# A change to a kernel

A Trainium2 kernel in raw Bass. Each change is traced through the code before it is run; then its result is given, and at the end why.

## The inputs

The reference program's inputs, by name, type and shape:

~~~text
x: float32 [16, 64, 512]
ctx_4096: float32 [16, 64, 512]
pos_BxS2: int32 [16, 64]
mask_BxSxS2_ik0: int32 [16, 64, 64]
L0_attn_mask: int32 [512, 512]
L0_attn_weight: float32 [512, 512]
L0_attn_bias: float32 [512]
L0_xattn_Wq: float32 [512, 4096]
L0_xattn_Wk: float32 [512, 1024]
L0_xattn_Wv: float32 [512, 1024]
L0_xattn_Wo: float32 [4096, 512]
L0_ffn_A: float32 [4, 16, 512]
L0_ffn_B: float32 [4, 512, 16]
L0_ffn_Wr: float32 [4, 512]
~~~

## The kernel

This version passes the check below. Parts that the changes do not touch are left out, as marked.

~~~python
from contextlib import ExitStack
import numpy as np
import concourse.bass as bass
from concourse import mybir
F32 = mybir.dt.float32
F32R = mybir.dt.float32r
I32 = mybir.dt.int32
ALU = mybir.AluOpType
ACT = mybir.ActivationFunctionType
AX = mybir.AxisListType
P = 128
HALF = P // 2
BLK = 32
BANK = 512
HEADS, KV_HEADS, HEAD_DIM = 32, 8, 128
GROUP = HEADS // KV_HEADS
# ... lines 17 to 44 left out
def decoder_layer(nc, x, ctx_in, pos, smask, w_mask, w_attn, bias, wq, wk, wv, wo, lora_a, lora_b, w_router,
                  consts, out):
    B, S, E = x.shape
    TOK = B * S
    TILES = TOK // P
    CH = E // P
    UTOK = BANK
    UTILES = UTOK // P
    UB = UTOK // S
    PAIRS = KV_HEADS // 2
    PW = 2 * HEAD_DIM
    HW = GROUP * HEAD_DIM
    UNITS = TOK // UTOK
# ... lines 58 to 64 left out
    k_dram = nc.dram_tensor("k_scratch", (KV_HEADS, P, TOK), F32, kind="Internal").ap()
    v_dram = nc.dram_tensor("v_scratch", (KV_HEADS, P, TILES, HEAD_DIM), F32, kind="Internal").ap()
    with ExitStack() as stack:
# ... lines 68 to 71 left out
        bank = [stack.enter_context(nc.psum_tensor(f"bank{i}", [P, BANK], F32)) for i in range(8)]
        QK, SC, TR, WO = bank[0:2], bank[2:4], bank[4:6], bank[6:8]
        RING = [*WO, *QK]
        CTX_T = [*TR, *QK, *WO, *TR]
        W_T = [*TR, *WO]
        SMALL_T = TR
        LAST_OUT = RING
        FFN_X = SC
        FFN_MG = TR
        FFN_GT = RING[0:2]
        FFN_Y = [RING[2], RING[3], SC[0], SC[1], RING[0], TR[0], TR[1], RING[2]]
        with ExitStack() as shared:
            k_rot, late_f32 = (shared.enter_context(nc.sbuf_tensor(n, shape, F32)) for n, shape in (
                ("k_rot", [P, KV_HEADS, TOK]), ("late_f32", [P, 10 * BANK])))
        k_split = sb("k_split", [P, KV_HEADS, TOK], F32R)
# ... lines 87 to 91 left out
        xacc = sb("xacc", [P, TILES, E])
# ... lines 93 to 100 left out
        mid_hi = sb("mid_hi", [P, GROUP * UTOK], F32R)
# ... lines 102 to 106 left out
        raw = sb("raw", [P, TILES, E])
# ... lines 108 to 129 left out
        turned = sb("turned", [P, 2, BANK])
        pT = sb("pT", [P, 2, BANK])
        v_now = sb("v_now", [P, TILES, HEAD_DIM])
# ... lines 133 to 181 left out
        g_scale = sb("g_scale", [P, TILES])
        f_var = sb("f_var", [P, TILES])
        f_rstd = sb("f_rstd", [P, TILES])
# ... lines 185 to 188 left out
        d_ctx = [sem(f"d_ctx{i}") for i in range(TILES)]
        d_x = [sem(f"d_x{i}") for i in range(TILES)]
# ... lines 191 to 199 left out
        c11_added, t1_added = sem("c11_added"), sem("t1_added")
        qk_filled, qk_act, qk_dve = sem("qk_filled"), sem("qk_act"), sem("qk_dve")
# ... lines 202 to 204 left out
        wo_filled, x_added = sem("wo_filled"), sem("x_added")
        scores_ready, pT_ready = sem("scores_ready"), sem("pT_ready")
        o_filled, o_hi, o_lo = sem("o_filled"), sem("o_hi"), sem("o_lo")
# ... lines 208 to 218 left out
        s_turned, capped, maxed, max_moved, max_full, shift_done = (sem(n) for n in (
            "s_turned", "capped", "maxed", "max_moved", "max_full", "shift_done"))
# ... lines 221 to 225 left out
        TR_W = TILES
        TR_SETUP = TR_W + CH
        TR_STAGE1 = TR_SETUP + 4 * PAIRS
        QK_K = UNITS
        QK_Q = QK_K + KV_HEADS * UNITS
        ADDED_1 = TILES
        LAST = KV_HEADS * UNITS - 1
        def norm1_index(p):
            return 0 if isinstance(p, int) and p == 0 else 2 * p - 1
        def norm2_index(p):
            return 2 * PAIRS - 1 if isinstance(p, int) and p == PAIRS - 1 else 2 * p + 2
        def v_bank(v):
            return SC[v % 2][:, :].rearrange("p (t g d) -> p t g d", t=2, g=2)
        def late_v_stage(v):
            return raw[:, TILES - 4 + v, :]
        def v_stage(v):
            return turned[:, v % 2, :].rearrange("p (g t d) -> p t g d", t=2, g=2)
        def ring(t, n):
            return RING[(2 * t + n) % 4]
        def q_bank(u, t, h):
            if isinstance(u, int) and u == 1:
                return (*QK, *SC)[h]
            return ring(1 - t, h)
        def fast_count(g, j):
            return 2 * (g - FIRST_FAST) + j + 1
        FILLED = {1: (c11_filled, 4, 0), 2: (c11_filled, 4, 2), 6: (c21_filled, 6, 0), 7: (c21_filled, 6, 2),
                  4: (c21_filled, 6, 4), 5: (t1_filled, 4, 0), 3: (t1_filled, 4, 2)}
        def wait_filled(engine, i, g, j):
            done, per_group, place = FILLED[i]
            engine.wait_ge(done, per_group * (g - FIRST_FAST) + place + j + 1)
        SUM_PLACE = {7: 1, 5: 2, 6: 3, 3: 4}
        WEIGHT_PLACE = {1: 1, 2: 2, 4: 3, 7: 4, 6: 5, 5: 6, 3: 7}
# ... lines 258 to 264 stand in the diff
            return FIRST_PLACE[i] if is_first(g) else 7 * (g - FIRST_FAST) + WEIGHT_PLACE[i]
        def weight_sum(i, g):
            if is_first(g) and i in (7, 6, 3):
                return FIRST_SUM[{7: 7, 6: 6, 3: 5}[i]]
            return RAW_OF[i]
        def wait_summed(engine, i, g):
            engine.wait_ge(w_summed, 4 * (g - FIRST_FAST) + SUM_PLACE[i])
        def wait_rounded(engine, i, g):
            engine.wait_ge(w_rounded, weight_count(i, g))
        def wait_ready(engine, i, g):
            engine.wait_ge(w_ready, weight_count(i, g))
        def u_count(i, g, j):
            return 4 * (g - FIRST_FAST) + {6: 0, 7: 2}[i] + j + 1
        def t1_count(i, g, j):
            return 4 * (g - FIRST_FAST) + {5: 0, 3: 2}[i] + j + 1
        def o_bank(t, r, par):
            return TR[par] if r else ring(t, par)
        def o_rows(b):
            return b[:, :].rearrange("p (i h q) -> p i h q", i=2, h=GROUP)
        def o_view(m, r, par):
            v = m.rearrange("p h (r i par q) -> p r par i h q", r=2, i=2, par=2)
            return v[:, r, par]
        def use_parity(use):
            return use[1] % 2
# ... lines 289 to 292 left out
        def _(sp):
# ... lines 294 to 306 left out
            for n in range(TILES):
# ... lines 308 to 314 left out
            def store_v(p, v):
                sp.wait_ge(v_copied, 4 * p + v + 1)
                sp.dma_start(v_dram[bass.ds(2 * p, 2), :, 2 * v:2 * v + 2, :].rearrange("g p t d -> p g (t d)"),
                             turned[:, v % 2, :].rearrange("p (g n) -> p g n", g=2)).then_inc(d_stored[v % 2], 16)
            def next_wv(p):
                if isinstance(p, int) and p == 0:
# ... lines 321 to 339 left out
            for n in range(4, TILES):
# ... lines 341 to 364 left out
            sp.wait_ge(biased, TILES)
# ... lines 366 to 420 left out
            with sp.Fori(2, KV_HEADS - 2) as g:
                stage2(g)
            stage2(KV_HEADS - 2, last=True)
            for n in range(TILES):
                sp.wait_ge(f_added if n < UTILES else f_out, n % UTILES + 1)
                sp.dma_start(out_rows[n * P:(n + 1) * P, :], xacc[:, n, :]).then_inc(d_out, 16)
            sp.wait_ge(d_out, 16 * TILES)
        @block.tensor
        def _(pe):
# ... lines 430 to 437 left out
            def project_v(p, v, tiles=(0, 1), first=False):
                if 0 in tiles and (not isinstance(p, int) or 4 * p + v >= 2):
                    pe.wait_ge(v_copied, 4 * p + v - 1)
                for j in tiles:
                    tile = 2 * v + j
                    tok = slice(tile * P, (tile + 1) * P)
                    for c in range(CH):
                        if first and j == 0:
                            pe.wait_ge(wv0_split, c + 1)
                        m = mm3(SC[v % 2][:, j * PW:(j + 1) * PW], (ctxT_hi[:, c, tok], ctxT_lo[:, c, tok]),
# ... lines 448 to 463 left out
            for n in range(TILES):
                transpose_ctx(n)
            pe.wait_ge(tr_dve, TILES)
# ... lines 467 to 491 left out
            def project_k_tile(p, h, t, by_head=False):
                n, b = (2 * t + h, h) if by_head else (2 * h + t, t)
                pe.wait_ge(qk_dve, QK_K + 4 * p + n - 1)
# ... lines 495 to 505 left out
            def transpose_norm(p, second):
                for j in range(2):
                    k = 4 * p + 2 * second + j
                    pe.wait_ge(ln_out, 2 * (norm2_index(p) if second else norm1_index(p)) + j + 1)
                    pe.wait_ge(tr_dve, TR_W + j + 1 if isinstance(k, int) and k < 2 else TR_SETUP + k - 1)
                    transpose_tile(TR[j], (norm2 if second else norm1)[:, j, :]).then_inc(tr_filled, 1)
            def linear(p, j):
# ... lines 513 to 518 left out
                m.then_inc(wo_filled, 1)
# ... lines 520 to 557 left out
            def late_v(v):
                pe.wait_ge(shift_done, v - 1)
                for j in range(2):
                    tok = slice((2 * v + j) * P, (2 * v + j + 1) * P)
                    for c in range(CH):
                        m = mm3(TR[v % 2][:, j * PW:(j + 1) * PW], (ctxT_hi[:, c, tok], ctxT_lo[:, c, tok]),
# ... lines 564 to 574 left out
            def next_q(u, t, h, new_wq=None):
                if h < 2:
                    pe.wait_ge(x_added, ADDED_1 + UTILES * (u - 2) + h + 3)
                    pe.wait_ge(qk_dve, QK_Q + GROUP * u + h + 3)
# ... lines 579 to 581 left out
            def second_q(h):
                if h < 2:
                    pe.wait_ge(qk_dve, QK_Q + h + 1)
                else:
                    pe.wait_ge(s_turned, h - 1)
                project_q(1, 1, h)
            def scores(u, t):
                if not isinstance(u, int) or u > 0:
                    pe.wait_ge(s_turned, 2 * u)
                pe.wait_ge(rotated, QK_Q + GROUP * u + GROUP)
                for bp in range(UB // 2):
                    for par in range(2):
                        batch = 2 * bp + par
                        m = pe.matmul(SC[bp // 2][row_half(par), (bp % 2) * 256:(bp % 2 + 1) * 256],
# ... lines 596 to 599 left out
            def times_v(g, u, t, tiles_out=2):
                pe.wait_ge(d_v, 16 * g + 16)
                if tiles_out:
                    pe.wait_ge(x_added, ADDED_1 + UTILES * (u - 1) + tiles_out)
                for r in range(2):
                    pe.wait_ge(pT_ready, 2 * u + r + 1)
                    if r:
                        pe.wait_ge(v_copied, 4 * PAIRS)
                    for i in range(2):
                        for par in range(2):
                            cols = slice(i * 256, (i + 1) * 256)
                            m = pe.matmul(o_bank(t, r, par)[:, cols], v_now[row_half(par), t * UTILES + 2 * r + i, :],
                                          pT[row_half(par), r, cols], start=True, stop=True)
                    m.then_inc(o_filled, 1)
            def project_out(u, i, dst):
                w_hi, w_lo = (wq_hi, wq_lo) if isinstance(u, int) and u >= LAST - 1 else (wo_hi, wo_lo)
                pe.wait_ge(o_lo, 4 * u + 2 * (i // 2) + 2)
                tok = slice(i * P, (i + 1) * P)
                for h in range(GROUP):
                    m = mm3(dst[:, :], (oT_hi[:, h, tok], oT_lo[:, h, tok]),
                            (w_hi[:, h, :], w_lo[:, h, :]), h == 0, h == GROUP - 1)
                m.then_inc(wo_filled, 1)
            def output_tile(g, u, t, i):
                pe.wait_ge(wo_split, GROUP * (g + 1))
                if not isinstance(u, int) or u < LAST - 1:
                    pe.wait_ge(qk_dve, QK_Q + GROUP * (u + 2) + i + 1)
                project_out(u, i, ring(1 - t, i))
            def unit(u, t, g_out, new_wq=None, first=False):
                scores(u, t)
                times_v(g_out, u - 1, 1 - t, tiles_out=0 if first else 2)
# ... lines 630 to 633 left out
            for h in range(GROUP):
                if h < 2:
                    pe.wait_ge(qk_dve, QK_Q - 1 + h)
                else:
                    pe.wait_ge(x_added, ADDED_1 - 3 + h)
# ... lines 639 to 659 left out
            def m2(u, g):
                weights_of(2, g)
                for j in range(2):
                    pe.wait_ge(s_turned, 2 * u + j + 1)
                    multiply(2, j, SC[j])
            def odd_unit(g, last=False):
                u = 2 * g + 1
                pe.wait_ge(c11_added, fast_count(g + 1, 1))
                pe.wait_ge(x_added, ADDED_1 + UTILES * (u - 2) + 3)
                scores(u, 1)
                times_v(g, u - 1, 0, tiles_out=4)
                weights_of(6, g + 1)
                for j in range(2):
                    pe.wait_ge(m1_kept, fast_count(g + 1, j))
                    multiply(6, j, RING[2 + j], first=False, last=False)
                weights_of(7, g + 1)
                for j in range(2):
                    pe.wait_ge(u_kept, u_count(6, g + 1, j))
                    multiply(7, j, RING[2 + j], first=False, last=False)
                weights_of(4, g + 1)
                for j in range(2):
                    pe.wait_ge(u_kept, u_count(7, g + 1, j))
                    multiply(4, j, RING[2 + j], first=False)
                if last:
                    weights_of(5, g + 1)
                    pe.wait_ge(o_lo, 4 * u - 2)
                    for j in range(2):
                        multiply(5, j, RING[j], last=False)
                    weights_of(3, g + 1)
                    for j in range(2):
# ... lines 690 to 701 stand in the diff
                pe.wait_ge(qk_dve, QK_Q + GROUP * (u + 1) + 3)
                project_out(u - 1, 1, RING[2])
                pe.wait_ge(qk_dve, QK_Q + GROUP * (u + 1) + 4)
                project_out(u - 1, 2, RING[3])
                project_out(u - 1, 3, RING[1])
            def last_even_unit(g):
# ... lines 708 to 714 stand in the diff
                    project_out(u - 1, i, dst)
            def even_unit(g):
                u = 2 * g + 2
                scores(u, 0)
                times_v(g, u - 1, 1, tiles_out=3)
                weights_of(5, g + 1)
                for j in range(2):
                    pe.wait_ge(x_added, ADDED_1 + UTILES * (u - 2) + (4 if j else 1))
                    multiply(5, j, RING[j], last=False)
                weights_of(1, g + 2)
                pe.wait_ge(o_lo, 4 * u - 2)
                for j in range(2):
                    multiply(1, j, RING[2 + j], last=False)
                weights_of(3, g + 1)
                for j in range(2):
                    pe.wait_ge(t1_added, t1_count(5, g + 1, j))
                    multiply(3, j, RING[j], first=False)
                m2(u, g + 2)
                pe.wait_ge(t1_added, t1_count(3, g + 1, 0))
                project_out(u - 1, 0, RING[0])
                for j in range(2):
                    pe.wait_ge(c11_added, fast_count(g + 2, j))
                    project_out(u - 1, 1 + j, SC[j])
                pe.wait_ge(t1_added, t1_count(3, g + 1, 1))
                project_out(u - 1, 3, RING[1])
# ... lines 740 to 745 left out
            times_v(1, 3, 1)
# ... lines 747 to 751 left out
            for j in range(2):
                pe.wait_ge(qk_dve, QK_Q + GROUP * 5 + 3 + j)
                multiply(1, j, RING[2 + j], last=False)
            m2(4, FIRST_FAST)
            for i in range(2, UTILES):
                pe.wait_ge(x_added, ADDED_1 + UTILES * 3 + i - 1)
                project_out(3, i, RING[i - 2])
            with pe.Fori(2, KV_HEADS - 2) as g:
# ... lines 760 to 762 left out
            odd_unit(KV_HEADS - 2, last=True)
            pe.wait_ge(d_k, 16 * (KV_HEADS - 1))
            last_even_unit(KV_HEADS - 2)
            def ffn_transpose(*tiles):
                for n in tiles:
                    if n < 2:
                        pe.wait_ge(s_turned, 2 * LAST + 2)
                    pe.wait_ge(x_added, ADDED_1 + UTILES * (LAST - 1) + n + 1)
# ... lines 771 to 778 left out
                    j = n % UTILES
                    for c in range(CH):
                        m = pe.matmul(FFN_MG[n // UTILES][:, j * P:j * P + ER + EXPERTS],
                                      ffn_xT[:, j, c * P:(c + 1) * P], arT[:, c, :], start=(c == 0), stop=(c == CH - 1))
                    m.then_inc(f_mg, 1)
            def ffn_turn(t):
                pe.wait_ge(f_gated, t + 1)
                pe.wait_ge(x_added, ADDED_1 + UTILES * LAST + t + 1)
                for j in range(UTILES):
                    m = pe.transpose(FFN_GT[t][0:ER, j * P:(j + 1) * P], gated[:, j, :], ident)
                m.then_inc(f_gT, 1)
            def ffn_up(*tiles):
                for n in tiles:
                    pe.wait_ge(b_split, 2)
                    pe.wait_ge(f_gT_lo, n // 2 + 1)
                    if n < 2:
                        pe.wait_ge(x_added, ADDED_1 + UTILES * LAST + n + 3)
                    if n == TILES - 1:
                        pe.wait_ge(f_scaled, 1)
                    j = n % UTILES
                    cols = slice(j * P, (j + 1) * P)
                    pe.matmul(FFN_Y[n][:, :], gm_split[:, cols], b_twice, start=True, stop=False)
                    pe.matmul(FFN_Y[n][:, :], gm_split[:, cols], b_low_twice, start=False, stop=True).then_inc(f_y, 1)
            def last_out(i):
# ... lines 803 to 808 stand in the diff
            for i in range(UTILES):
                output_tile(KV_HEADS - 1, LAST - 1, 0, i)
            ffn_transpose(0, 1)
            times_v(KV_HEADS - 1, LAST, 1)
            ffn_transpose(2, 3)
            last_out(0)
            last_out(1)
            last_out(2)
            last_out(3)
            ffn_down(0, 1, 2, 3)
            ffn_transpose(4, 5)
            ffn_down(4, 5)
            ffn_transpose(6, 7)
            ffn_turn(0)
            ffn_down(6, 7)
            ffn_up(0, 1, 2, 3)
            ffn_turn(1)
            ffn_up(4, 5, 6, 7)
        @block.scalar
        def _(act):
            def copy(dst, src):
                return act.activation(dst, src, ACT.Copy)
            def tok_tile(m, n):
                return m[:, :, bass.ds(n * P, P)]
# ... lines 833 to 842 left out
            def copy_v(p, v):
                act.wait_ge(v_filled, 4 * p + v + 1)
                if not isinstance(p, int) or 2 * p + v // 2 > 0:
# ... lines 846 to 855 left out
            for n in range(TILES):
# ... lines 857 to 881 left out
            def first_norm_hi(p, j):
                act.wait_ge(tr_filled, TR_SETUP + 4 * p + j + 1)
                if j:
                    act.wait_ge(wo_filled, 2 * p + 1)
                copy(xn1T_hi, TR[j][:, :]).then_inc(tr_act, 1)
# ... lines 887 to 890 left out
            def second_norm_hi(p):
                for j in range(2):
                    act.wait_ge(tr_filled, TR_SETUP + 4 * p + 2 + j + 1)
                    copy(tok_tile(xnT_hi, 2 * p + j), bank_chunks(TR[j])).then_inc(tr_act, 1)
# ... lines 895 to 897 left out
            def late_copy_v(v):
                act.wait_ge(v_filled, 4 * (PAIRS - 1) + v + 1)
                copy(late_v_stage(v).rearrange("p (g t d) -> p t g d", t=2, g=2),
                     TR[v % 2][:, :].rearrange("p (t g d) -> p t g d", t=2, g=2)).then_inc(v_copied, 1)
# ... lines 902 to 936 left out
            def round_wq(g):
                act.wait_ge(d_wq, 16 * g + 16)
                act.wait_ge(qk_filled, QK_Q - 2 if isinstance(g, int) and g == 0 else QK_Q + 2 * GROUP * g)
                for c in range(CH):
                    copy(wq_hi[:, c, :], wq_raw[:, c, :]).then_inc(wq_hi_done, 1)
            def round_wo(g):
                act.wait_ge(wo_filled, TILES * (g + 1))
                for h in range(GROUP):
                    if h % 2 == 0:
                        act.wait_ge(d_wo[h // 2], 16 * g + 16)
                    copy(wo_hi[:, h, :], wo_raw[:, h, :]).then_inc(wo_hi_done, 1)
            def swap_q(u, t, h):
                swap_halves((QK_Q + GROUP * u, h), q_bank(u, t, h))
            def shift_halves(dst, src, j):
                part = slice(0, 2) if j is None else slice(j, j + 1)
                for quad in range(P // BLK):
                    other = quad ^ 1
                    c = copy(dst[quad * BLK:(quad + 1) * BLK, part, :], src[other * BLK:(other + 1) * BLK, part, :])
                return c
            def move_max(u, j=None):
                act.wait_ge(maxed, 2 * u + (2 if j is None else j + 1))
                shift_halves(other_max, half_max, j).then_inc(max_moved, 2 if j is None else 1)
            def move_sum(u, j=None):
                act.wait_ge(summed, 2 * u + (2 if j is None else j + 1))
                shift_halves(other_sum, half_sum, j).then_inc(sum_moved, 2 if j is None else 1)
            def exponentials(u, *halves):
                for j in halves or range(2):
                    act.wait_ge(shift_done, 2 * u + j + 1)
                    act.activation(turned[:, j, :], turned[:, j, :], ACT.Exp, scale=SCORE_SCALE).then_inc(exp_done, 1)
            def output_hi(u, t):
                for r in range(2):
                    act.wait_ge(o_filled, 2 * u + r + 1)
                    for par in range(2):
                        copy(o_view(oT_hi, r, par), o_rows(o_bank(t, r, par))).then_inc(o_hi, 1)
            def unit(u, t):
                swap_q(u + 1, 1 - t, 0)
                move_max(u)
                swap_q(u + 1, 1 - t, 1)
                exponentials(u)
                if u == 4:
                    round_weight(7, FIRST_FAST)
                    round_weight(6, FIRST_FAST)
                move_sum(u)
                swap_q(u + 1, 1 - t, 2)
                if u == 4:
                    round_weight(1, FIRST_FAST)
                    round_weight(2, FIRST_FAST)
                swap_q(u + 1, 1 - t, 3)
            round_wq(0)
            swap_halves((QK_K + 4 * (PAIRS - 1), 2), QK[0])
            swap_halves((QK_K + 4 * (PAIRS - 1), 3), QK[1])
            swap_q(0, 0, 0)
            swap_q(0, 0, 1)
            second_norm_hi(PAIRS - 1)
            swap_q(0, 0, 2)
            swap_q(0, 0, 3)
            small_weights()
            swap_q(1, 1, 0)
# ... lines 995 to 1005 left out
            def round_weight(i, g):
# ... lines 1007 to 1012 left out
                elif i in (1, 2, 4, 5):
                    act.wait_ge(qk_filled, QK_Q + 2 * GROUP * FIRST_FAST)
# ... lines 1015 to 1027 left out
            def swap_sum(u, h, src, done, n):
                use = (QK_Q + GROUP * u, h)
# ... lines 1030 to 1038 left out
            def swap_c22(g, j):
                swap_sum(2 * g + 1, j, q_rot[1][:, :, 2 + j, :], t1_added, t1_count(5, g, j))
            def swap_c12(g, j):
                swap_sum(2 * g + 1, 2 + j, q_rot[1][:, :, j, :], t1_added, t1_count(3, g, j))
            def round_wo_head(g, h):
                if h == 0:
                    act.wait_ge(wo_filled, TILES * (g + 1))
                if h % 2 == 0:
                    act.wait_ge(d_wo[h // 2], 16 * g + 16)
                copy(wo_hi[:, h, :], wo_raw[:, h, :]).then_inc(wo_hi_done, 1)
            def odd_unit(g, last=False):
                swap_c11(g + 1, 0)
                swap_c11(g + 1, 1)
                round_wo_head(g, 0)
                output_hi(2 * g, 0)
                keep_u2(g + 1, 0)
                round_wo_head(g, 1)
                keep_u2(g + 1, 1)
                round_wo_head(g, 2)
                keep_u3(g + 1, 0)
                round_wo_head(g, 3)
                keep_u3(g + 1, 1)
                move_max(2 * g + 1)
                swap_c21(g + 1, 0)
                exponentials(2 * g + 1)
                swap_c21(g + 1, 1)
                move_sum(2 * g + 1)
# ... lines 1066 to 1079 stand in the diff
                output_hi(2 * g + 1, 1)
                swap_c22(g + 1, 0)
                swap_c22(g + 1, 1)
                keep_m1(g + 2, 0)
                keep_m1(g + 2, 1)
                round_weight(7, g + 2)
                round_weight(6, g + 2)
                swap_c12(g + 1, 0)
                move_max(2 * g + 2)
                swap_c12(g + 1, 1)
                exponentials(2 * g + 2)
                move_sum(2 * g + 2)
                for i in (5, 3):
                    round_weight(i, g + 2)
            round_wq(1)
            output_hi(0, 0)
            round_wo(0)
            unit(1, 1)
            output_hi(1, 1)
            unit(2, 0)
            round_wq(2)
            output_hi(2, 0)
            round_wo(1)
            round_x(7, X7_F32, x_summed, 1)
            round_x(6, X6_F32, x_summed, 2)
            unit(3, 1)
            output_hi(3, 1)
# ... lines 1107 to 1114 left out
            with act.Fori(2, KV_HEADS - 2) as g:
                odd_unit(g)
                even_unit(g)
            odd_unit(KV_HEADS - 2, last=True)
            last_even_unit(KV_HEADS - 2)
            for n in range(2):
                act.wait_ge(d_wo[n], 16 * KV_HEADS)
            wait_filled(act, 5, KV_HEADS - 1, 1)
            for h in range(GROUP):
                copy(wq_hi[:, h, :], wo_raw[:, h, :]).then_inc(wo_hi_done, 1)
            output_hi(LAST - 1, 0)
# ... lines 1126 to 1145 left out
            output_hi(LAST, 1)
# ... lines 1147 to 1161 left out
        def _(dve):
# ... lines 1163 to 1205 left out
            for n in range(TILES):
# ... lines 1207 to 1230 left out
            def sines(t):
# ... lines 1232 to 1234 left out
                dve.tensor_copy(sinT[HALF:P, tok], QK[t][HALF:P, :]).then_inc(qk_dve, 1)
# ... lines 1236 to 1245 left out
            def rope(use, src, dst, t):
# ... lines 1247 to 1251 left out
                tt(cos_part[:, b, :], src[:, :], cosT[:, tok], ALU.mult).then_inc(qk_dve, 1)
# ... lines 1253 to 1259 left out
            def first_norm_lo(p, j):
                dve.wait_ge(tr_act, TR_SETUP + 4 * p + j + 1)
                lo_part(xn1T_lo, TR[j][:, :], xn1T_hi).then_inc(tr_dve, 1)
            def second_norm_lo(p):
                for j in range(2):
                    dve.wait_ge(tr_act, TR_SETUP + 4 * p + 2 + j + 1)
                    lo_part(tok_tile(xnT_lo, 2 * p + j), bank_chunks(TR[j]), tok_tile(xnT_hi, 2 * p + j)).then_inc(tr_dve, 1)
            def add_linear(p, j):
                rows = x_rows_of(p)(j)
                dve.wait_ge(biased, 2 * p + j + 1)
                dve.wait_ge(wo_filled, 2 * p + j + 1)
                tt(rows, rows, WO[j][:, :], ALU.add).then_inc(x_added, 1)
            def second_norm_stats(p):
                dve.wait_ge(x_added, 2 * p + 2)
# ... lines 1274 to 1297 left out
            for n in range(4, TILES):
# ... lines 1299 to 1314 left out
            dve.wait_ge(d_cap, 16 * 2 * (P // BLK))
            dve.tensor_scalar(cap[:, :, :, :], cap[:, :, :, :].bitcast(I32), 0.0, NO_CAP, ALU.not_equal, ALU.mult).then_inc(cap_step, 1)
            dve.wait_ge(cap_step, 1)
            dve.tensor_scalar(cap[:, :, :, :], cap[:, :, :, :], MASK_FILL, None, ALU.add).then_inc(cap_step, 1)
            rope_k(PAIRS - 1, 0, 0, by_head=True)
            rope_k(PAIRS - 1, 1, 0, by_head=True)
            first_norm_lo(PAIRS - 1, 1)
            add_linear(PAIRS - 1, 0)
            rope_k(PAIRS - 1, 0, 1, by_head=True)
            rope_k(PAIRS - 1, 1, 1, by_head=True)
            add_linear(PAIRS - 1, 1)
            second_norm_stats(PAIRS - 1)
            second_norm_apply(PAIRS - 1)
            dve.wait_ge(d_small, 16 * (2 + CH))
            dve.bn_stats(a_stats[:, :], ar_rows).then_inc(a_step, 1)
            dve.wait_ge(a_step, 1)
            dve.bn_aggr(a_mean[:, :], a_stats[:, :]).then_inc(a_step, 1)
            dve.wait_ge(a_step, 2)
            dve.tensor_scalar(ar_rows, ar_rows, a_mean[:, 0:1], None, ALU.subtract).then_inc(a_step, 1)
            def by_block(a):
                return a.rearrange("p (n k) -> p n k", k=BLK)
            def spread(a):
                return a.unsqueeze(2).broadcast_to([P, ROWS, BLK])
            def turn_scores(u, j):
# ... lines 1339 to 1345 stand in the diff
                    dve.wait_ge(b_split, 2)
                dve.wait_ge(scores_ready, 2 * u + j + 1)
                dve.transpose(turned_bank(u, j)[:, :], SC[j][:, :]).then_inc(s_turned, 1)
            def cap_scores(u, t, j):
                dve.wait_ge(s_turned, 2 * u + j + 1)
                n = t * UTILES + 2 * j
                a = turned_bank(u, j)[:, :].rearrange("p (n h k) -> p n h k", n=2, h=GROUP)
                tt(a, a, cap[:, n:n + 2, :, :].rearrange("p n i k -> p n (i k)").unsqueeze(2)
                   .broadcast_to([P, 2, GROUP, S]), ALU.min).then_inc(capped, 1)
            def find_max(u, j):
                dve.wait_ge(capped, 2 * u + j + 1)
                dve.tensor_reduce(half_max[:, j, :], by_block(turned_bank(u, j)[:, :]), AX.X, ALU.max).then_inc(maxed, 1)
            def join_max(u, j=None):
                part, done, n = (slice(0, 2), 2, 2) if j is None else (slice(j, j + 1), j + 1, 1)
                dve.wait_ge(maxed, 2 * u + done)
                dve.wait_ge(max_moved, 2 * u + done)
                tt(row_max[:, part, :], half_max[:, part, :], other_max[:, part, :], ALU.max).then_inc(max_full, n)
            def shift(u, j):
                dve.wait_ge(max_full, 2 * u + j + 1)
                tt(by_block(turned[:, j, :]), by_block(turned_bank(u, j)[:, :]), spread(row_max[:, j, :]),
                   ALU.subtract).then_inc(shift_done, 1)
            def find_sum(u, j):
                dve.wait_ge(exp_done, 2 * u + j + 1)
                dve.tensor_reduce(half_sum[:, j, :], by_block(turned[:, j, :]), AX.X, ALU.add).then_inc(summed, 1)
            def join_sum(u, j=None):
                part, done, n = (slice(0, 2), 2, 2) if j is None else (slice(j, j + 1), j + 1, 1)
                dve.wait_ge(summed, 2 * u + done)
                dve.wait_ge(sum_moved, 2 * u + done)
                tt(row_sum[:, part, :], half_sum[:, part, :], other_sum[:, part, :], ALU.add).then_inc(sum_full, n)
                dve.wait_ge(sum_full, 2 * u + done)
                dve.reciprocal(row_inv[:, part, :], row_sum[:, part, :]).then_inc(inverted, n)
            def last_normalise(j):
                dve.wait_ge(inverted, 2 * LAST + j + 1)
                tt(by_block(turned[:, j, :]), by_block(turned[:, j, :]), spread(row_inv[:, j, :]),
                   ALU.mult).then_inc(probs_ready, 1)
            def turn_probs(u, j):
                dve.wait_ge(probs_ready, 2 * u + j + 1)
                dve.transpose(pT[:, j, :], turned[:, j, :]).then_inc(pT_ready, 1)
            def output_lo(u, t, *halves):
                for r in halves or range(2):
# ... lines 1386 to 1388 left out
            def q_cos(u, t, h):
                n, b = QK_Q + GROUP * u + h, h % 2
                dve.wait_ge(rotated, n - 1)
                dve.wait_ge(qk_act, n + 1)
                tt(cos_part[:, b, :], q_bank(u, t, h)[:, :], cosT[:, t * UTOK:(t + 1) * UTOK], ALU.mult).then_inc(qk_dve, 1)
            def q_add(u, h, t=None):
                n, b = QK_Q + GROUP * u + h, h % 2
                dve.wait_ge(qk_dve, n + 1)
                dve.wait_ge(rope_sin, n - QK_K + 1)
                t = u % 2 if isinstance(u, int) else t
                if isinstance(u, int) and u == 1 and h == 0:
                    dve.wait_ge(d_kept[0], 48)
                tt(q_rot[t][:, :, h, :], by_batch(cos_part[:, b, :]), by_batch(swapped[:, b, :]), ALU.add).then_inc(rotated, 1)
            def add_output(u, t, i, src):
                dve.wait_ge(wo_filled, TILES + UTILES * u + i + 1)
                rows = xacc[:, t * UTILES + i, :]
                tt(rows, rows, src[:, :], ALU.add).then_inc(x_added, 1)
            def first_unit():
# ... lines 1407 to 1422 left out
                join_sum(0, 0)
                q_cos(1, 1, 3)
                q_add(1, 3)
                join_sum(0, 1)
# ... lines 1427 to 1432 left out
            def add_c11(g, j):
                add_kept(2, g, j, SC[j], q_rot[0][:, :, j, :], (m1_kept, fast_count(g, j)), c11_added)
            def add_c22(g, j):
                add_kept(5, g, j, RING[j], q_rot[1][:, :, 2 + j, :], (u_kept, u_count(7, g, j)), t1_added)
            def add_c12(g, j):
                add_kept(3, g, j, RING[j], q_rot[1][:, :, j, :], (u_kept, u_count(6, g, j)), t1_added)
            def sum_cos(u, h, t, src):
                n, b = QK_Q + GROUP * u + h, h % 2
                dve.wait_ge(rotated, n - 1)
                dve.wait_ge(qk_act, n + 1)
                tt(by_batch(cos_part[:, b, :]), src, by_batch(cosT[:, t * UTOK:(t + 1) * UTOK]), ALU.mult).then_inc(qk_dve, 1)
            def sum_add(u, h, t, head):
                n, b = QK_Q + GROUP * u + h, h % 2
                dve.wait_ge(qk_dve, n + 1)
                dve.wait_ge(rope_sin, n - QK_K + 1)
                tt(q_rot[t][:, :, head, :], by_batch(cos_part[:, b, :]), by_batch(swapped[:, b, :]), ALU.add).then_inc(rotated, 1)
            def last_odd_unit(g):
# ... lines 1450 to 1454 left out
                for j in range(2):
                    cap_scores(u, 1, j)
                sum_cos(u + 1, 1, 0, q_rot[0][:, :, 1, :])
                for j in range(2):
                    find_max(u, j)
                sum_add(u + 1, 0, 0, 0)
                join_max(u)
                shift(u, 0)
                shift(u, 1)
                add_c22(g + 1, 0)
                add_c22(g + 1, 1)
                sum_cos(u + 1, 2, 0, by_batch(RING[2][:, :]))
                sum_add(u + 1, 1, 0, 1)
                find_sum(u, 0)
                find_sum(u, 1)
                sum_cos(u + 1, 3, 0, by_batch(RING[3][:, :]))
                sum_add(u + 1, 2, 0, 2)
                add_c12(g + 1, 0)
                add_c12(g + 1, 1)
                join_sum(u)
                sum_add(u + 1, 3, 0, 3)
                add_output(u - 1, 0, 0, SC[0])
                add_output(u - 1, 0, 1, SC[1])
# ... lines 1478 to 1488 stand in the diff
                    turn_scores(u, j)
# ... lines 1490 to 1495 stand in the diff
                join_max(u)
# ... lines 1497 to 1512 stand in the diff
                u = 2 * g + 1
                output_lo(u - 1, 0)
                for j in range(2):
                    turn_scores(u, j)
                sum_cos(u + 1, 0, 0, q_rot[0][:, :, 0, :])
                for j in range(2):
                    cap_scores(u, 1, j)
                sum_cos(u + 1, 1, 0, q_rot[0][:, :, 1, :])
                for j in range(2):
                    find_max(u, j)
                sum_add(u + 1, 0, 0, 0)
                join_max(u)
                shift(u, 0)
                shift(u, 1)
                sum_cos(u + 1, 2, 0, by_batch(RING[2][:, :]))
                sum_add(u + 1, 1, 0, 1)
                find_sum(u, 0)
                find_sum(u, 1)
                sum_cos(u + 1, 3, 0, by_batch(RING[3][:, :]))
                sum_add(u + 1, 2, 0, 2)
                join_sum(u)
                sum_add(u + 1, 3, 0, 3)
                add_output(u - 1, 0, 0, RING[0])
                add_output(u - 1, 0, 1, RING[2])
                turn_probs(u, 0)
                turn_probs(u, 1)
                add_output(u - 1, 0, 2, RING[3])
                add_output(u - 1, 0, 3, RING[1])
            def even_unit(g):
# ... lines 1542 to 1552 left out
                sum_add(u + 1, 0, 1, 2)
                add_c12(g + 1, 0)
                sum_add(u + 1, 1, 1, 3)
# ... lines 1556 to 1567 left out
                sum_add(u + 1, 2, 1, 0)
                join_sum(u)
                sum_add(u + 1, 3, 1, 1)
                add_output(u - 1, 1, 0, RING[0])
                add_output(u - 1, 1, 1, SC[0])
                add_output(u - 1, 1, 2, SC[1])
                turn_probs(u, 0)
                turn_probs(u, 1)
                add_output(u - 1, 1, 3, RING[1])
            def unit(u, t):
# ... lines 1578 to 1593 left out
                join_sum(u)
# ... lines 1595 to 1597 left out
                add_output(u - 1, 1 - t, 0, ring(t, 0))
                q_add(u + 1, 3)
                add_output(u - 1, 1 - t, 1, ring(t, 1))
# ... lines 1601 to 1606 left out
                add_output(u - 1, 1 - t, 2, last_two[0])
                add_output(u - 1, 1 - t, 3, last_two[1])
# ... lines 1609 to 1624 left out
            with dve.Fori(2, KV_HEADS - 2) as g:
                odd_unit(g)
                even_unit(g)
            last_odd_unit(KV_HEADS - 2)
            last_even_unit(KV_HEADS - 2)
            def ffn_stats(*tiles):
                done = 4 * PAIRS + tiles[-1] + 1
                carry_wait()
                for j, n in enumerate(tiles):
# ... lines 1634 to 1639 left out
                for j, n in enumerate(tiles):
# ... lines 1641 to 1692 left out
            def add_last(i):
                add_output(LAST, 1, i, LAST_OUT[i])
# ... lines 1695 to 1703 left out
            add_output(LAST - 1, 0, 0, ring(1, 0))
            find_sum(LAST, 0)
            find_sum(LAST, 1)
            add_output(LAST - 1, 0, 1, ring(1, 1))
            join_sum(LAST, 0)
            last_normalise(0)
            turn_probs(LAST, 0)
            join_sum(LAST, 1)
            last_normalise(1)
            turn_probs(LAST, 1)
            add_output(LAST - 1, 0, 2, ring(1, 2))
            add_output(LAST - 1, 0, 3, ring(1, 3))
            output_lo(LAST, 1)
            dve.wait_ge(x_added, ADDED_1 + UTILES * LAST)
# ... lines 1718 to 1721 left out
            dve.wait_ge(x_added, ADDED_1 + UTILES * LAST + 2)
            ffn_stats(4, 5)
            add_last(2)
            dve.wait_ge(x_added, ADDED_1 + UTILES * LAST + 3)
            ffn_stats(6)
            add_last(3)
            dve.wait_ge(x_added, ADDED_1 + UTILES * LAST + 4)
# ... lines 1729 to 1733 left out
            for n in range(UTILES, TILES):
                ffn_result(n)
        @block.gpsimd
        def _(pool):
# ... lines 1738 to 1785 left out
            def q_sin(u, t, h):
                n, b = QK_Q + GROUP * u + h, h % 2
                pool.wait_ge(qk_act, n + 1)
                pool.tensor_tensor(swapped[:, b, :], swapped[:, b, :], sinT[:, t * UTOK:(t + 1) * UTOK],
                                   ALU.mult).then_inc(rope_sin, 1)
            def normalise(u, j):
                pool.wait_ge(inverted, 2 * u + j + 1)
                rows = turned[:, j, :].rearrange("p (n k) -> p n k", k=BLK)
# ... lines 1794 to 1811 left out
            def sum_x(n, dst, a, b, op):
                pool.wait_ge(x_summed, n - 1)
                pool.tensor_tensor(dst, a, b, op).then_inc(x_summed, 1)
            def split_x(i, value):
                pool.wait_ge(x_rounded, X_PLACE[i])
                lo_part(X_OF[i][1], value, X_OF[i][0]).then_inc(x_ready, 1)
            def sum_weights(g):
                wait_ready(pool, 4, g)
                sum_w(7, g, A11_RAW, A21_RAW, ALU.subtract)
                sum_w(5, g, A21_RAW, A22_RAW, ALU.add)
                wait_summed(pool, 5, g)
                sum_w(6, g, A22_RAW, A11_RAW, ALU.subtract)
                wait_summed(pool, 6, g)
                sum_w(3, g, A12_RAW, A22_RAW, ALU.subtract)
            def split_weight(i, g):
                wait_rounded(pool, i, g)
                lo_part(W_OF[i][1], weight_sum(i, g), W_OF[i][0]).then_inc(w_ready, 1)
            def odd_unit(g, last=False):
                u = 2 * g + 1
                q_sin(u + 1, 0, 0)
                q_sin(u + 1, 0, 1)
                split_wo(g)
                q_sin(u + 1, 0, 2)
                q_sin(u + 1, 0, 3)
# ... lines 1836 to 1848 stand in the diff
                u = 2 * g + 2
                q_sin(u + 1, 1, 0)
                q_sin(u + 1, 1, 1)
                q_sin(u + 1, 1, 2)
                q_sin(u + 1, 1, 3)
                split_weight(7, g + 2)
                split_weight(6, g + 2)
                normalise(u, 0)
                normalise(u, 1)
                split_weight(5, g + 2)
                split_weight(3, g + 2)
            split_wq(0)
            inverse_std(norm2_index(PAIRS - 1))
            for h in range(GROUP):
                q_sin(0, 0, h)
            for h in range(GROUP):
                q_sin(1, 1, h)
            normalise(0, 0)
            normalise(0, 1)
            split_wq(1)
            split_wo(0)
            q_sin(2, 0, 0)
            q_sin(2, 0, 1)
            q_sin(2, 0, 2)
            normalise(1, 0)
            normalise(1, 1)
            q_sin(2, 0, 3)
            pool.wait_ge(d_kept[0], 48)
            pool.wait_ge(tr_dve, TR_SETUP + 4 * PAIRS)
            pool.wait_ge(wo_filled, TILES)
# ... lines 1879 to 1882 left out
            q_sin(3, 1, 0)
            pool.wait_ge(x_joined, 2)
            pool.tensor_tensor(X7_F32, X7_F32, B12_F32, ALU.subtract).then_inc(x_summed, 1)
            q_sin(3, 1, 1)
            pool.wait_ge(x_joined, 4)
            sum_x(2, X6_F32, X7_F32, B11_F32, ALU.add)
            q_sin(3, 1, 2)
            normalise(2, 0)
            normalise(2, 1)
            q_sin(3, 1, 3)
# ... lines 1893 to 1895 left out
            q_sin(4, 0, 0)
            q_sin(4, 0, 1)
            sum_x(4, X4_F32, B21_F32, X6_F32, ALU.subtract)
            q_sin(4, 0, 2)
            normalise(3, 0)
            normalise(3, 1)
            q_sin(4, 0, 3)
# ... lines 1903 to 1905 left out
            q_sin(5, 1, 0)
            split_weight(7, FIRST_FAST)
            q_sin(5, 1, 1)
            split_weight(6, FIRST_FAST)
            q_sin(5, 1, 2)
# ... lines 1911 to 1914 left out
            q_sin(5, 1, 3)
# ... lines 1916 to 1920 left out
            with pool.Fori(2, KV_HEADS - 2) as g:
                odd_unit(g)
                even_unit(g)
            odd_unit(KV_HEADS - 2, last=True)
            last_even_unit(KV_HEADS - 2)
            for h in range(GROUP):
                pool.wait_ge(wo_hi_done, GROUP * (KV_HEADS - 1) + h + 1)
                lo_part(wq_lo[:, h, :], wo_raw[:, h, :], wq_hi[:, h, :]).then_inc(wo_split, 1)
            for n in range(TILES):
# ... lines 1930 to 1951 left out
~~~

## The check

Each version is built for the chip and then run in the instruction-level simulator with its race detector on. The run must end, and the outputs must be finite and agree with the reference within bounds. A version can fail by a data race, a semaphore race, a deadlock, NaN or inf, wrong values, a read of memory that it has not written, or a refusal by the build. The simulator fills memory that was never written with NaN and refuses most reads of bytes that still belong to an earlier tile.

## Change 1, to the kernel above

~~~diff
--- before.py
+++ after.py
@@ -258,7 +258,7 @@
         FIRST_PLACE = {7: 1, 6: 2, 1: 3, 2: 4, 4: 5, 5: 6, 3: 7}
         X_PLACE = {7: 1, 6: 2, 5: 3, 4: 4}
         def turned_bank(u, j):
-            return RING[j] if isinstance(u, int) and u == LAST - 1 else TR[j]
+            return turned[:, j, :] if isinstance(u, int) and u == LAST - 1 else TR[j]
         def is_first(g):
             return isinstance(g, int) and g == FIRST_FAST
         def weight_count(i, g):
@@ -690,12 +690,11 @@
                         pe.wait_ge(t1_added, t1_count(5, g + 1, j))
                         multiply(3, j, RING[j], first=False)
                     pe.wait_ge(wo_split, GROUP * (g + 1))
-                    for i, dst in enumerate((*SC, *RING[2:4])):
-                        if i < 2:
-                            pe.wait_ge(s_turned, 2 * u + i + 1)
-                        else:
-                            pe.wait_ge(qk_dve, QK_Q + GROUP * (u + 1) + i + 1)
-                        project_out(u - 1, i, dst)
+                    for i in range(2):
+                        pe.wait_ge(s_turned, 2 * u + i + 1)
+                        project_out(u - 1, i, SC[i])
+                    pe.wait_ge(t1_added, t1_count(3, g + 1, 0))
+                    project_out(u - 1, 2, RING[0])
                     return
                 pe.wait_ge(wo_split, GROUP * (g + 1))
                 project_out(u - 1, 0, RING[0])
@@ -708,7 +707,10 @@
                 u = 2 * g + 2
                 pe.wait_ge(x_added, ADDED_1 + UTILES * (u - 2) + 2)
                 scores(u, 0)
-                times_v(g, u - 1, 1, tiles_out=4)
+                pe.wait_ge(qk_dve, QK_Q + GROUP * u + 4)
+                times_v(g, u - 1, 1, tiles_out=0)
+                pe.wait_ge(t1_added, t1_count(3, g + 1, 1))
+                project_out(u - 2, 3, RING[1])
                 for i, dst in enumerate((*SC, *RING[2:4])):
                     if i < 2:
                         pe.wait_ge(s_turned, 2 * u + i + 1)
@@ -803,6 +805,7 @@
                 if i < 2:
                     pe.wait_ge(x_added, ADDED_1 + UTILES * (LAST - 1) + i + 3)
                 project_out(LAST, i, LAST_OUT[i])
+            pe.wait_ge(x_added, ADDED_1 + UTILES * (LAST - 3) + 4)
             times_v(KV_HEADS - 1, LAST - 1, 0, tiles_out=0)
             pe.wait_ge(x_added, ADDED_1 + UTILES * (LAST - 2) + 4)
             scores(LAST, 1)
@@ -1066,14 +1069,14 @@
                 if last:
                     for j in range(2):
                         swap_c22(g + 1, j)
-                    for j in range(2):
-                        swap_c12(g + 1, j)
                     return
                 for i in (1, 2, 4):
                     round_weight(i, g + 2)
             def last_even_unit(g):
                 output_hi(2 * g + 1, 1)
+                swap_c12(g + 1, 0)
                 move_max(2 * g + 2)
+                swap_c12(g + 1, 1)
                 exponentials(2 * g + 2)
                 move_sum(2 * g + 2)
             def even_unit(g):
@@ -1339,7 +1342,7 @@
                 if not isinstance(u, int) or 0 < u != LAST - 1:
                     dve.wait_ge(o_lo, 4 * u)
                 elif u:
-                    dve.wait_ge(t1_added, t1_count(3, KV_HEADS - 1, j))
+                    dve.wait_ge(pT_ready, 2 * u)
                 else:
                     dve.wait_ge(tr_dve, TR_SETUP + 4 * PAIRS)
                     dve.wait_ge(small_copied, 1)
@@ -1478,11 +1481,9 @@
                 turn_probs(u, 0)
                 turn_probs(u, 1)
                 sum_cos(u + 2, 0, 1, q_rot[1][:, :, 2, :])
-                add_output(u - 1, 0, 2, RING[2])
+                add_output(u - 1, 0, 2, RING[0])
                 sum_cos(u + 2, 1, 1, q_rot[1][:, :, 3, :])
-                add_output(u - 1, 0, 3, RING[3])
                 sum_add(u + 2, 0, 1, 2)
-                sum_add(u + 2, 1, 1, 3)
             def last_even_unit(g):
                 u = 2 * g + 2
                 for j in range(2):
@@ -1490,6 +1491,7 @@
                 for j in range(2):
                     cap_scores(u, 0, j)
                 output_lo(u - 1, 1, 0)
+                sum_add(u + 1, 1, 1, 3)
                 for j in range(2):
                     find_max(u, j)
                 output_lo(u - 1, 1, 1)
@@ -1497,16 +1499,17 @@
                 shift(u, 0)
                 shift(u, 1)
                 sum_cos(u + 1, 2, 1, q_rot[1][:, :, 0, :])
-                add_output(u - 1, 1, 0, SC[0])
+                add_output(u - 2, 0, 3, RING[1])
                 find_sum(u, 0)
                 find_sum(u, 1)
                 sum_cos(u + 1, 3, 1, q_rot[1][:, :, 1, :])
+                join_sum(u)
                 sum_add(u + 1, 2, 1, 0)
-                join_sum(u)
+                add_output(u - 1, 1, 0, SC[0])
                 add_output(u - 1, 1, 1, SC[1])
-                sum_add(u + 1, 3, 1, 1)
                 turn_probs(u, 0)
                 turn_probs(u, 1)
+                sum_add(u + 1, 3, 1, 1)
                 add_output(u - 1, 1, 2, RING[2])
                 add_output(u - 1, 1, 3, RING[3])
             def odd_unit(g):
@@ -1836,13 +1839,15 @@
                 normalise(u, 0)
                 normalise(u, 1)
                 if last:
-                    for h in range(GROUP):
-                        q_sin(u + 2, 1, h)
+                    q_sin(u + 2, 1, 0)
+                    q_sin(u + 2, 1, 1)
                     return
                 for i in (1, 2, 4):
                     split_weight(i, g + 2)
                 sum_weights(g + 2)
             def last_even_unit(g):
+                q_sin(2 * g + 3, 1, 2)
+                q_sin(2 * g + 3, 1, 3)
                 normalise(2 * g + 2, 0)
                 normalise(2 * g + 2, 1)
             def even_unit(g):
~~~

### Trace

1. Hunks in order, with KV_HEADS=8, two units per head, LAST=15, last odd unit u=13 and last even unit u=14.
   - `turned_bank(14, j)` becomes SBUF `turned[:, j, :]` in place of `RING[j]`.
   - PE, last odd unit: tile 2 of unit 12 goes to RING[0] and tile 3 is dropped.
   - PE, last even unit: qk_dve wait, `times_v(13)` with tiles_out=0, then `project_out(12, 3, RING[1])`.
   - PE: new x_added wait ahead of `times_v(14)`.
   - ACT: `swap_c12` moves from the odd unit to the even one.
   - DVE: `turn_scores(14)` waits pT_ready in place of t1_added.
   - DVE, last odd and last even units: adds and sum_adds are reordered.
   - Pool: `q_sin(15, 2)` and `q_sin(15, 3)` move to the last even unit.

2. Is `turned` free when `turn_scores(14, j)` writes it? Its last reader for unit 13 is `turn_probs(13, j)`, which brings pT_ready to 28. The new wait is `2 * u` = 28. The Vector page says back-to-back queue order is not enough for visibility, but this is a semaphore wait. Cap runs in place after s_turned, find_max waits capped, and shift waits max_full, which follows maxed and max_moved. The exponential waits shift_done. The in-place `shift` has equal input and output patterns. Each step is closed by its own wait.

3. Operands: `dve.transpose(turned, SC[j])` reads PSUM and writes SBUF in F32. The `tt` forms then have two SBUF inputs, both starting at partition 0. Legal.

4. RING[0] for `project_out(12, 2)`: it held C22 plus the product of weight 3. `add_c12(7, 0)` reads it and increments t1_added; PE waits `t1_count(3, g + 1, 0)`. Both `swap_c12` and `sum_cos(15, 2)` read q_rot[1], not the bank. `wo_split` ≥ 28 precedes, and `project_out` waits o_lo ≥ 52. DVE's `add_output(12, 0, 2, RING[0])` names the same bank. Closed.

5. RING[2] and RING[3] in the last even unit: `times_v(13)` with r=0 writes ring(1, par) = RING[2], RING[3]. These held C21 for unit 14. The last DVE readers are `sum_cos(14, 2)` and `sum_cos(14, 3)`, the latter raising qk_dve to QK_Q+60. The new wait is QK_Q+4·14+4 = QK_Q+60. The ACT reads are covered because `sum_cos` waits qk_act n+1. No projection of unit 12 uses those banks now, so tiles_out=0 leaves no bank uncovered. The TR banks of r=1 held turned scores of unit 13, whose readers precede pT_ready 28. Banks hold.

6. What else did "all four projections before the next times_v" protect? The projection reads `oT_hi[:, h, tok]` and `oT_lo[:, h, tok]`, with no parity index. ACT's `output_hi(u, t)` writes the same `oT_hi` through `o_view(oT_hi, r, par)`. The view splits tokens as (r i par q) = 2·2·2·64, so r=1 covers tokens 256 to 511. Tile 3 is tokens 384 to 511, inside r=1.

7. PE order by hand, old: last odd unit projects unit 12 tiles 0, 1, 2, 3; then last even unit runs scores(14) and `times_v(13)`. The o_filled increments 27 and 28 came from matmuls behind every unit-12 projection. The TensorE page says matmuls start and complete in program order, so o_filled 28 also proved the reads of oT done.

8. PE order, new: tiles 0, 1, 2 of unit 12; scores(14); `times_v(g, u - 1, 1, tiles_out=0)`, whose r=1 `m.then_inc(o_filled, 1)` gives 28; then the t1_added wait; then `project_out(u - 2, 3, RING[1])`, which reads oT_hi tokens 384 to 511 of unit 12 for four heads.

9. ACT at that time: after `swap_c22` the first act of `last_even_unit` is `output_hi(2 * g + 1, 1)`, unit 13. For r=1 its only wait is `act.wait_ge(o_filled, 2 * u + r + 1)` = 28, and it then copies into oT_hi r=1. Could an earlier wait hold it? The printed body has no wait on wo_filled that counts a tile of unit 12, and none on x_added. `swap_c22` is tied to t1_added at `t1_count(5, g + 1, j)`, earlier than the projection. The body of `swap_sum` is partly left out, but it concerns `swapped`, and its calls here precede `times_v(13)` in every dependency. It cannot need wo_filled of tile 3: the inc for that tile stands behind `times_v(13)`.

10. Could PE be held instead? `project_out(12, 3)` waits o_lo ≥ 4·12+2+2 = 52, already met by unit 12, and t1_added, already set by DVE. Neither orders it before the ACT write. So PE reading tile 3 of oT_hi and ACT overwriting it with unit 13 both start from o_filled 28, with nothing between. Under some timings tile 3 of unit 12 also mixes in unit 13's attention output. `output_lo` lines are partly left out, so oT_lo is not judged; oT_hi suffices.

11. Does a deadlock come first? DVE in the last odd unit: `sum_cos(15, 0)` and `sum_cos(15, 1)` need swap_c22, which ACT still runs there; `sum_add(15, 0)` needs Pool's `q_sin(15, 0)`, still there. In the last even unit: `sum_add(15, 1)` needs `q_sin(15, 1)`, also done. ACT `swap_c12(0)`, move_max, `swap_c12(1)` need `add_c12` and the maxima. Pool's `q_sin(15, 3)` follows `swap_c12(1)`, before the normalise of unit 14, which only turn_probs(14) awaits. `sum_cos(15, 3)` waits rotated QK_Q+62, which h=0 and h=1 give. `add_output(12, 0, 3)` waits for a projection that PE reaches after pT_ready 28. No cycle in the printed waits.

12. Counts: add order is 12:0,1,2, then 12:3, then 13:0..3, matching PE's projection order, so wo_filled and x_added mean the same tiles. `times_v(14)` writes RING[0] and RING[1]; the new wait is ADDED_1+4·12+4 = ADDED_1+52, reached after unit 12's fourth add. Fine.

13. Weighing: bank reuse and semaphore counts hold, and no build rule or cycle stands out. The fault is the moved tile-3 projection reading single-buffered oT_hi after o_filled has released ACT to overwrite it. The missing order exists on every schedule, so the race detector is expected to report it before any output comparison. Forecast: data race.

Verdict before the run: it fails with a data race (chance of passing: 4 in 100).

### Result

The version failed with a data race.

~~~text
RaceCondition: Single-core race (core 0)
WRITE(mid_hi) without proper synchronization with prior op READ(mid_hi) which is PE instruction #2363, but this WRITE is only synchronized with PE instructions through #2361.
Prior Instruction I-2315 :  PE Matmult out=[dt.float32@bank7_set:[[512, 128], [1, 512]]] in=[dt.float32r@wide_lo_set+512:[[4096, 128], [1, 512]], dt.float32r@mid_hi_set+384:[[2048, 128], [1, 128]]] start_tensor_calc=False stop_tensor_calc=False tile_size=(128, 128) tile_position=(0, 0) 
Current Instruction I-3441 : ACT Activation wait:S[o_filled]>=28 out=[dt.float32r@mid_hi_set+256:[[2048, 128], [128, 2], [512, 4], [1, 64]]] in=[dt.float32@bank4_set:[[512, 128], [1, 512]], 0, 1, 0] func=ActivationFunctionType.Copy  update:S[o_hi]++1
~~~

## Trying a fix

Step 10 found it: ACT I-3441, released by o_filled 28, overwrites mid_hi from offset 256, while PE I-2315 still reads offset 384 into bank7, RING[1]. Projecting tile 3 before `times_v` lets o_filled 28 close that read and needs no new wait.

~~~diff
--- before.py
+++ after.py
@@ -709,7 +709,7 @@
                 scores(u, 0)
                 pe.wait_ge(qk_dve, QK_Q + GROUP * u + 4)
-                times_v(g, u - 1, 1, tiles_out=0)
                 pe.wait_ge(t1_added, t1_count(3, g + 1, 1))
                 project_out(u - 2, 3, RING[1])
+                times_v(g, u - 1, 1, tiles_out=0)
                 for i, dst in enumerate((*SC, *RING[2:4])):
                     if i < 2:
~~~

All four projections of unit 12 now precede both o_filled increments of unit 13. The t1_added wait adds no cycle, since DVE runs `add_c12(7, 1)` before `turn_probs(13)`, which `times_v` needs anyway. RING[1] is not written by `times_v(13)`, and the wo_filled order stays 12:3, then 13:0. The remaining risk is a second race hidden behind the first, in the moved swaps or in the reuse of `turned`; the printed waits show none. Chance of passing: 88 in 100.

The patched version passed the check.

The run confirms the cure: the message is gone and no second fault appeared. The patched version was not run on a chip. It also holds the r=0 matmuls of `times_v(13)` behind tile 3, although only r=1 needs that. It gives up the placement behind `times_v(13)`, but tile 3 stays in the last even unit. A `wo_filled` wait of 60 in ACT before the r=1 copy is another place to mend.

## Why change 1 failed

The rule comes from the code: of PE's own work, `o_filled` proves only what PE issued up to the incrementing matmul. Before the change, every projection of unit 12 stood ahead of `times_v(13)`, so that increment also proved their reads done. A chip would be exposed too: the Trainium skill's architecture page calls engines independent and unsynchronised access to shared memory a real hazard. Wrong numbers there were not run.

The trace in hindsight. The forecast before the run was right, and by the reported cause. Steps 6 to 10 decided it.

One reason in step 9 is false: "its calls here precede `times_v(13)` in every dependency". The PE waits for `times_v(13)` are `pT_ready` 27 and 28 and `qk_dve` QK_Q+60, among others, and none needs a swap of unit 15. `swap_c22` only stands before `output_hi` in ACT's queue. The step's last reason falls with it: since `times_v(13)` does not need the swap, the place of tile 3's increment behind `times_v(13)` does not show that the swap cannot wait for it. That step also rested on the partly unprinted `swap_sum`; the message settles it, showing no sufficient order. A slip in step 4 leaves its conclusion intact: RING[0] held the products of weights 5 and 3, not C22, which `swap_c22` reads from `q_rot[1]`. The link from `oT_hi` to `mid_hi` was unprinted and is borne out by the message. The patched version's pass agrees with step 11, which found no cycle, and with the bank and count checks.

To carry over. When a read on one queue is moved behind an instruction whose semaphore increment releases another engine, check every single buffer that engine then overwrites. Bank reuse can be sound while an SBUF operand of the moved matmul has lost its protection.
